# A change to a kernel

A Trainium2 kernel in raw Bass. Each change is traced through the code before it is run; then its result is given, and at the end why.

## The inputs

The reference program's inputs, by name, type and shape:

~~~text
x: float32 [2, 512, 128]
ctx_1024: float32 [2, 154, 128]
mask_BxS2_bk0: bool [2, 154]
mask_BxS_ik0: int32 [2, 512]
L0_xattn_Wq: float32 [32, 128]
L0_xattn_bq: float32 [32]
L0_xattn_Wk: float32 [32, 128]
L0_xattn_bk: float32 [32]
L0_xattn_Wo: float32 [128, 1024]
L0_xattn_bo: float32 [128]
L0_ffn_ln1_w: float32 [128]
L0_ffn_ln1_b: float32 [128]
L0_ffn_ln2_w: float32 [128]
L0_ffn_ln2_b: float32 [128]
L0_ffn_conv_w: float32 [128, 1, 3]
L0_ffn_attn_w: float32 [128, 384]
L0_ffn_proj_w: float32 [128, 128]
L0_ffn_router_w: float32 [128, 4]
L0_ffn_expert_wv: float32 [4, 128, 1024]
L0_ffn_expert_proj: float32 [4, 512, 128]
L1_xattn_Wq: float32 [128, 1024]
L1_xattn_Wkv: float32 [128, 2048]
L1_xattn_Wout: float32 [1024, 128]
L1_xattn_bout: float32 [128]
L1_ffn_Win: float32 [128, 64]
L1_ffn_bin_: float32 [64]
L1_ffn_W1: float32 [64, 16]
L1_ffn_b1: float32 [64, 16]
L1_ffn_W2: float32 [64, 16]
L1_ffn_b2: float32 [64]
L1_ffn_Wout: float32 [64, 128]
L1_ffn_bout: float32 [128]
~~~

## The kernel

This version passes the check below. Parts that the changes do not touch are left out, as marked.

~~~python
from contextlib import ExitStack
import numpy as np
import concourse.bass as bass
from concourse import mybir
F32 = mybir.dt.float32
BF16 = mybir.dt.bfloat16
I32 = mybir.dt.int32
U8 = mybir.dt.uint8
ALU = mybir.AluOpType
ACT = mybir.ActivationFunctionType
AX = mybir.AxisListType
P = 128
B, T, D = 2, 512, 128
QT = T // P
NT = B * QT
KEYS = 154
KM, KR = 128, 26
KPAD = 160
HA, HDA = 8, 4
HB, HDB = 16, 8
HC, HDC = 16, 64
GH = 8
BANK_HEADS = ((0, 3), (3, 6), (6, 8))
UW = GH * KEYS
BLK = GH + GH // 4
E, FF = 4, 512
FC = FF // P
SLOTS = QT + E - 1
NS = B * SLOTS
NEG = -1.0e30
EPS = 1.0e-5
# ... lines 32 to 45 left out
        self.eng, self.sem, self.n = eng, sem, 0
# ... lines 47 to 51 left out
class Carve:
    def __init__(self, tensor):
        self.t, self.at = tensor, 0
    def f32(self, cols, rows=P):
        a = self.t[0:rows, self.at:self.at + cols]
        self.at += cols
        return a
    def bf16(self, cols, rows=P):
        return self.f32(cols // 2, rows).bitcast(BF16)
def program(nc, t_in, out):
    ctx = ExitStack()
    with ctx:
        def sb(name, shape, dt=F32):
            return ctx.enter_context(nc.sbuf_tensor(name, shape, dt))
        def sem(name):
            return ctx.enter_context(nc.semaphore(name))
        X = sb("X", [P, NT, D])
        U = sb("U", [P, NT, D])
        XN = sb("XN", [P, NT, D])
        XT = sb("XT", [P, B, T])
# ... lines 72 to 88 left out
        mraw = sb("mraw", [P, 2, GH])
        umax = sb("umax", [P, 2, GH])
        usum = sb("usum", [P, 3, GH])
        urec = sb("urec", [P, 3, GH])
# ... lines 93 to 101 left out
        slotk = sb("slotk", [P, SLOTS, E - 1])
        lower = sb("lower", [P, 2 * E, E * QT])
        over = sb("over", [P, E, QT])
        sums = sb("sums", [P, 2 * E, E * QT])
# ... lines 106 to 109 left out
        past = sb("past", [P, SLOTS, E - 1])
        slotw = sb("slotw", [P, SLOTS, E - 1])
# ... lines 112 to 114 left out
        rw = sb("rw", [P, E])
        b2r = sb("b2r", [M1, P])
        wout2 = sb("wout2", [P, D])
        WW = sb("WW", [P, GH, D])
        win2 = sb("win2", [P, P])
# ... lines 120 to 126 stand in the diff
        c = Carve(cw)
        wkC = c.f32(HC * HDC)
# ... lines 129 to 135 stand in the diff
        vaug = c.f32(B * QT * HB * 32).rearrange("p (b t h m) -> p b t h m", b=B, t=QT, h=HB)
        yg = c.f32(4 * T).rearrange("p (g q) -> p g q", g=4)
        yn = c.f32(QT * D).rearrange("p (t d) -> p t d", t=QT)
        yT = c.f32(T).rearrange("p (t q) -> p t q", t=QT)
        BIGW = 22000
        big = sb("big", [P, BIGW])
        c = Carve(big)
        Pt = [c.f32(UW).rearrange("p (h k) -> p h k", h=GH) for _ in range(3)]
        PN = [c.f32(BLK * P) for _ in range(2)]
        PT = [c.f32(BLK * P).rearrange("p (n q) -> p n q", n=BLK) for _ in range(2)]
        K4 = c.f32(B * 2 * KEYS).rearrange("p (b j k) -> p b j k", b=B, j=2)
# ... lines 147 to 150 left out
        at = c.at
        wk4, wq4 = c.f32(P), c.f32(P)
        zeroA = big[:, at:c.at]
# ... lines 154 to 157 left out
        mask_words = c.f32(B * KEYS // 4).bitcast(I32)
        masku = mask_words.bitcast(U8).rearrange("p (b k) -> p b k", b=B)
        assert c.at <= BIGW, c.at
        c = Carve(big)
        ks, qs = [], []
        for b in range(B):
            ks.append(c.bf16(HB * T, SHIFT).rearrange("p (h t) -> p h t", h=HB))
            qs.append(c.bf16(HB * T, SHIFT).rearrange("p (h t) -> p h t", h=HB))
        at = c.at
# ... lines 167 to 169 left out
        assert c.at <= BIGW, c.at
        c.at = at
        PTb = c.f32(8 * T).rearrange("p (n q) -> p n q", n=8)
        assert c.at <= BIGW, c.at
        c = Carve(big)
        wv = c.f32(E * 2 * FF).rearrange("p (e n) -> p e n", e=E)
        c.at = HB * T - E * FC * D
        pj = c.f32(E * FC * D).rearrange("p (e f d) -> p e f d", e=E, f=FC)
        c.at = HB * T
# ... lines 179 to 181 left out
        YS = c.f32(B * SLOTS * D).rearrange("p (b s d) -> p b s d", b=B, s=SLOTS)
        assert c.at <= 2 * HB * T
        c.at = 2 * HB * T + 8 * T
        XS = c.f32(SLOTS * D).rearrange("p (s d) -> p s d", s=SLOTS)
        assert c.at <= BIGW, c.at
        XST = [HC2[:].rearrange("p b t -> p (b t)"), HT[:].rearrange("p b t -> p (b t)")]
        c = Carve(big)
        c.at = 3 * UW + 4 * BLK * P
        sT = c.f32(B * T)
        RJ = c.f32(GH * B * T).rearrange("p (j t) -> p j t", j=GH)
        inner = c.f32(2 * B * T).rearrange("p (r t) -> p r t", r=2)
        assert c.at <= BIGW, c.at
        PS = ctx.enter_context(nc.psum_tensor("PS", [P, 8, 512], F32))
        scr_qk = nc.dram_tensor("scr_qk", (B, 2, SPLIT, HB, T), BF16, kind="Internal").ap()
        scr_x = [nc.dram_tensor(f"scr_x{b}", (SLOTS * P, D), F32, kind="Internal").ap() for b in range(B)]
# ... lines 197 to 223 stand in the diff
        zeroed = sem("zeroed")
        zeroedC = sem("zeroedC")
        LNS = ("a", "u", "b", "m", "c", "d")
        ln_var = {n: sem(f"ln_var_{n}") for n in LNS}
        ln_rstd = {n: sem(f"ln_rstd_{n}") for n in LNS}
        ln_norm = {n: sem(f"ln_norm_{n}") for n in LNS}
        ln_turned = {n: sem(f"ln_turned_{n}") for n in LNS if n != "u"}
        ln_T = {n: sem(f"ln_T_{n}") for n in LNS if n != "u"}
        preA_mm, preA_act = sem("preA_mm"), sem("preA_act")
# ... lines 233 to 239 stand in the diff
        unit_norm = {s: sem(f"unit_norm_{s}") for s in "AC"}
        unit_turned = {s: sem(f"unit_turned_{s}") for s in "AC"}
        unit_PT = {s: sem(f"unit_PT_{s}") for s in "AC"}
        tile_mm = {s: sem(f"tile_mm_{s}") for s in "AC"}
        tile_added = {s: sem(f"tile_added_{s}") for s in "AC"}
# ... lines 245 to 249 left out
        stack_ready = [[sem(f"stack_ready{b}_{g}") for g in range(HB // HG)] for b in range(B)]
# ... lines 251 to 275 left out
        UNITS = {"A": NT, "C": 2 * NT}
        PER = {"A": 1, "C": 2}
        LN_BANK = 7
        R_AT, R_COLS = 64, (QT + 1) * E
        Q4_BANK = (2, 7)
        LN_B_BANK = (3, LN_BANK)
# ... lines 282 to 288 stand in the diff
        PART_PIECES = ((0, 1), (3, 4), (2,))
        LAST = 2
        J_JOIN = GH - 2
        J_FIRST = 2
        J_EARLY1 = 4
# ... lines 294 to 302 left out
        SLOT_PARTS = ((0, QT), (QT, SLOTS))
        N_LNM, N_RANK, N_LNC = 2, 3, SLOTS + 4
        U_LNC, U_LND = 2 * QT - 1, 2 * QT + 6
        PREA = [(kind, b, k) for b in range(B) for kind, k in (("vw", 0), ("vw", 1), ("vr", 0))]
# ... lines 307 to 313 left out
        ident = cst[:, 0, :]
# ... lines 315 to 317 left out
        def _(sp):
            i = t_in
            sp.dma_start(ctxT[:, :, 0:KEYS], i["ctxT"]).then_inc(ld_a, 16)
            sp.dma_start(cst[:], i["consts"]).then_inc(ld_cst, 16)
            sp.wait_ge(zeroed, Z_OWN)
# ... lines 323 to 326 left out
            sp.dma_start(mask_words, i["mask_keys"].to_broadcast([P, B * KEYS // 4])).then_inc(ld_mask, 16)
            sp.dma_start(vec[:], i["vec"]).then_inc(ld_vec, 16)
            sp.dma_start(rowv[:], i["rows"].unsqueeze(0).to_broadcast([P, R_N, D])).then_inc(ld_rows, 16)
# ... lines 330 to 332 left out
            sp.dma_start(wqT, i["C_WqT"].rearrange("(c p) d -> p c d", p=P)).then_inc(ld_c, 16)
            sp.wait_ge(zeroed, Z_WOUT)
            for j in range(2):
                sp.dma_start(woutZ[64 * j:64 * j + 64, :, j, :],
                             i["C_Wout"].rearrange("(c j e) o -> j e c o", j=2, e=HDC)[j]).then_inc(ld_c, 16)
# ... lines 338 to 341 left out
            sp.wait_ge(zeroed, Z_SLOT)
            for b in range(B):
                sp.dma_start(scr_x[b].rearrange("(s p) d -> p s d", p=P),
                             zrow[:].unsqueeze(1).to_broadcast([P, SLOTS, D])).then_inc(slots_zeroed, 16)
# ... lines 346 to 348 left out
            sp.wait_ge(tile_mm["A"], NT)
            for b in range(B):
                sp.dma_start(ks[b][SPLIT:SHIFT].rearrange("r h t -> r (h t)").rearrange("r (n p) -> r n p", p=P),
                             onesb[0:3].unsqueeze(1).to_broadcast([3, HB * T // P, P])).then_inc(ones_ready, 16)
            for b in range(B):
                for a in range(3):
                    sp.wait_ge(part_ready[b], a + 1)
                    sp.dma_start(scr_qk[b, 1].rearrange("(x y d) h t -> y (d h) x t", x=3, y=3)[a],
                                 P3[:, 1, a, :].unsqueeze(1).to_broadcast([P, 3, T])).then_inc(scr_written[b], 16)
                    sp.dma_start(scr_qk[b, 0].rearrange("(x y d) h t -> x (d h) y t", x=3, y=3)[a],
                                 P3[:, 0, a, :].unsqueeze(1).to_broadcast([P, 3, T])).then_inc(scr_written[b], 16)
# ... lines 360 to 379 left out
            for b in range(B):
                sp.wait_ge(y_ready, SLOTS * (b + 1))
                sp.dma_start(scr_y[b].rearrange("(s p) d -> p s d", p=P), YS[:, b]).then_inc(slots_stored[b], 16)
            for k, ((lo, hi), _) in enumerate(PIECES):
                sp.wait_ge(ffn_added, k + 1)
                sp.dma_start(out.rearrange("b (t p) d -> p (b t) d", p=P)[:, lo:hi, :], X[:, lo:hi, :]).then_inc(stored, 16)
            sp.wait_ge(stored, 16 * len(PIECES))
        @block.gpsimd
        def _(pool):
            pool.memset(zeroA, 0.0).then_inc(zeroed, 1)
            pool.memset(ctxT[:, :, KEYS:KPAD], 0.0).then_inc(zeroed, 1)
            pool.memset(minus_half[:], -0.5).then_inc(zeroed, 1)
            pool.memset(onesb[:], 1.0).then_inc(zeroed, 1)
            for r in range(2):
                pool.memset(PN[r][:, GH * P:BLK * P], 0.0).then_inc(zeroed, 1)
            pool.wait_ge(zeroed, Z_EARLY)
            def ln_rsqrt(name, seqs=range(B), tiles=None):
                for b in seqs:
                    pool.wait_ge(ln_var[name], b + 1)
                    s = slice(*(tiles or (b * QT, b * QT + QT)))
                    pool.tensor_tensor(rstd[:, s], ve[:, s], minus_half[:, s], ALU.pow).then_inc(ln_rstd[name], 1)
            def unit_norms(st, between={}):
                for u in range(UNITS[st]):
                    if u in between:
                        between[u]()
                    pool.wait_ge(unit_rec[st], u + 1)
                    if u >= 2:
                        pool.wait_ge(unit_turned[st], u - 1)
                    r = urec[:, u % 3, :].unsqueeze(2)
                    pn = PN[u % 2]
                    pool.tensor_tensor(pn[:, 0:GH * P].rearrange("p (h k) -> p h k", h=GH),
                                       Pt[u % 3][:, :, 0:KM], r.to_broadcast([P, GH, KM]), ALU.mult).then_inc(unit_norm[st], 1)
                    pool.tensor_tensor(pn[:, GH * P:BLK * P].rearrange("p (h k) -> p h k", h=GH)[:, :, 0:KR],
                                       Pt[u % 3][:, :, KM:KEYS], r.to_broadcast([P, GH, KR]), ALU.mult).then_inc(unit_norm[st], 1)
# ... lines 414 to 416 left out
            pool.memset(woutZ, 0.0).then_inc(zeroed, 1)
            pool.memset(zrow[:], 0.0).then_inc(zeroed, 1)
            pool.memset(chosen[:], 0.0).then_inc(zeroed, 1)
            pool.iota(fullk[:], [[0, E], [P, QT]], base=0, channel_multiplier=0, allow_small_or_imprecise_dtypes=True).then_inc(zeroed, 1)
            pool.iota(slotk[:], [[1, SLOTS], [0, E - 1]], base=0, channel_multiplier=0, allow_small_or_imprecise_dtypes=True).then_inc(zeroed, 1)
            for s in range(SLOTS):
                pool.memset(slotw[:, s, :], float(E ** s)).then_inc(zeroed, 1)
            for r, base in enumerate((0, -1)):
                pool.iota(lower[:, E * r:E * r + E].rearrange("p r (e k) -> p r e k", e=E), [[-1, E], [1, E], [0, QT]], base=base,
# ... lines 426 to 432 stand in the diff
            pool.wait_ge(tile_mm["A"], NT)
            ln_rsqrt("b", (1,))
            pool.wait_ge(qk_ready, B)
            pool.wait_ge(scr_written[0], 16 * 6)
            pool.tensor_copy(P3[:, :, 0, :], qk).then_inc(part_ready[1], 1)
# ... lines 438 to 463 left out
            pool.memset(PN[0][:, GH * P:BLK * P], 0.0).then_inc(zeroedC, 1)
            def second_blocks():
                pool.wait_ge(unit_norm["C"], 2)
                pool.wait_ge(moe_mm, NS)
                pool.memset(PN[1][:, GH * P:BLK * P], 0.0).then_inc(zeroedC, 1)
# ... lines 469 to 475 left out
        def _(dve):
# ... lines 477 to 494 left out
            def units_A(between={}):
                for u in range(NT + 1):
                    if u < NT:
                        s = PS[:, 0:4, 0:2 * KEYS].rearrange("p g (j k) -> p g j k", j=2)
                        dve.wait_ge(scores_mm["A"], 4 * (u + 1))
                        own(dve.tensor_reduce(mraw[:, u % 2, :].rearrange("p (g j) -> p g j", j=2), s, AX.X, ALU.max))
                        own.wait()
                        own(dve.tensor_scalar(umax[:, u % 2, :], mraw[:, u % 2, :], LEAST, None, ALU.max))
                        own.wait()
                        if u >= 3:
                            dve.wait_ge(unit_norm["A"], 2 * (u - 2))
                        for k in range(2):
                            m = umax[:, u % 2, 4 * k:4 * k + 4].rearrange("p (g j) -> p g j", j=2)
                            dve.scalar_tensor_tensor(
                                Pt[u % 3][:, 4 * k:4 * k + 4, :].rearrange("p (g j) k -> p g j k", j=2), s[:, 2 * k:2 * k + 2], LEAST,
                                m.unsqueeze(3).to_broadcast([P, 2, 2, KEYS]), ALU.max, ALU.subtract).then_inc(unit_shift["A"], 1)
                    if u >= 1:
                        v = u - 1
                        dve.wait_ge(unit_exp["A"], v + 1)
                        dve.reciprocal(urec[:, v % 3, :], usum[:, v % 3, :]).then_inc(unit_rec["A"], 1)
                    if u >= 4:
                        add_tile("A", u - 4)
                    if u in between:
                        between[u]()
            def units(st, bias, between={}):
                op0 = ALU.add
                n_u = UNITS[st]
                for u in range(n_u + 1):
                    if u >= 4 and (u - 4) % PER[st] == PER[st] - 1:
# ... lines 524 to 530 stand in the diff
                        sc = bias(u)
                        own(dve.tensor_scalar(umax[:, u % 2, :], mraw[:, u % 2, :], sc, None, op0))
                    if u >= 1:
                        v = u - 1
                        dve.wait_ge(unit_exp[st], v + 1)
                        dve.reciprocal(urec[:, v % 3, :], usum[:, v % 3, :]).then_inc(unit_rec[st], 1)
                    if u < n_u:
                        own.wait()
                        if u >= 3:
                            dve.wait_ge(unit_norm[st], 2 * (u - 2))
                        for k, (h0, h1) in enumerate(BANK_HEADS):
                            s = PS[:, k, 0:(h1 - h0) * KEYS].rearrange("p (h k) -> p h k", h=h1 - h0)
                            dve.scalar_tensor_tensor(
                                Pt[u % 3][:, h0:h1, :], s, sc,
                                umax[:, u % 2, h0:h1].unsqueeze(2).to_broadcast([P, h1 - h0, KEYS]),
                                op0, ALU.subtract).then_inc(unit_shift[st], 1)
                    if u in between:
                        between[u]()
            def add_tile(st, n):
                dve.wait_ge(tile_mm[st], n + 1)
                dve.tensor_tensor(X[:, n, :], PS[:, OUT_BANK[st], 0:D], X[:, n, :], ALU.add).then_inc(tile_added[st], 1)
            for b in range(B):
                ln_stats("a", X, b, lambda: dve.wait_ge(ld_x[b], 16))
            ln_apply("a", X, XN, 0)
            dve.wait_ge(ld_cst, 16)
            own(dve.tensor_reduce(e4, ident.rearrange("p (g r) -> p r g", g=4)[:, ROW1, :], AX.X, ALU.add))
            dve.wait_ge(wq_mm, 1)
            dve.wait_ge(zeroed, Z_OWN)
            dve.tensor_copy(wq4_own, PS[:, 1, 0:HA * HDA].rearrange("p (g r) -> p g r", g=4)).then_inc(wq_ready, 1)
            dve.wait_ge(ld_own, 16 * 4)
            for g in range(4):
                r = slice(32 * g, 32 * g + 32)
# ... lines 563 to 568 left out
            def keys_by_head():
                dve.wait_ge(k4_mm, 1)
                dve.wait_ge(ld_mask, 16)
                for j in range(2):
                    own(dve.tensor_scalar(K4[:, :, j, :], PS[:, 0, 0:B * KEYS].rearrange("p (b k) -> p b k", b=B),
# ... lines 574 to 595 left out
            def ln_u_stats(b):
                ln_stats("u", X, b, lambda: dve.wait_ge(tile_added["A"], QT * b + QT))
# ... lines 598 to 600 left out
            def convolve(b):
                dve.wait_ge(ln_T["b"], b + 1)
                dve.wait_ge(zeroed, Z_ALL)
# ... lines 604 to 629 left out
            add_tile("A", NT - 3)
            ln_apply("b", U, XN, 0)
            add_tile("A", NT - 2)
            convolve(0)
            add_tile("A", NT - 1)
# ... lines 635 to 653 left out
            def maximum(m):
                b, n = divmod(m, 32)
                hp, qt = divmod(n, QT)
                for heads, bank, mm_done, max_done, count in max_parts(m):
# ... lines 658 to 660 left out
                    dve.tensor_reduce(mB[:, b, h:h + k, qt], PS[:, bank:bank + k, 0:(qt + 1) * P],
                                      AX.X, ALU.max).then_inc(max_done, 1)
# ... lines 663 to 668 left out
            def normalise_outputs(b):
                for qt in range(QT):
# ... lines 671 to 677 left out
                    dve.tensor_tensor(yn[:, qt].rearrange("p (h d) -> p h d", h=HB), yv[:, :, 0:HDB],
                                      rB[:, n % 2, :].unsqueeze(2).to_broadcast([P, HB, HDB]), ALU.mult).then_inc(y_norm, 1)
# ... lines 680 to 688 left out
            def route(b):
# ... lines 690 to 703 left out
                dve.wait_ge(zeroed, Z_ALL)
# ... lines 705 to 729 left out
            def fold_last():
# ... lines 731 to 735 left out
                dve.tensor_tensor(cbias[:], PS[:, LN_BANK, 0:D], rowv[:, R_BOUT2, :], ALU.add).then_inc(cb_ready, 1)
# ... lines 737 to 751 left out
            def add_experts(b):
                dve.wait_ge(gathered[b], 16 * QT)
                s = slice(QT * b, QT * b + QT)
                dve.tensor_tensor(X[:, s, :], X[:, s, :], XN[:, s, :], ALU.add).then_inc(moe_added, 1)
# ... lines 756 to 779 left out
            for n in range(NS):
# ... lines 781 to 790 left out
                elif n == N_LNC:
                    add_experts(0)
                    ln_stats("c", X, 0, lambda: dve.wait_ge(moe_added, 1))
# ... lines 794 to 796 left out
            def ln_c_stats():
                add_experts(1)
                ln_stats("c", X, 1, lambda: dve.wait_ge(moe_added, B))
# ... lines 800 to 808 left out
            units("C", lambda u: rowbias[:, tile(u // 2)], {
# ... lines 810 to 813 left out
                2 * QT + 3: lambda: ln_stats("d", X, 0, lambda: dve.wait_ge(tile_added["C"], QT)),
                2 * QT + 5: ln_d_first})
            def sum_inner(b, js):
# ... lines 817 to 819 left out
                for j in js:
# ... lines 821 to 825 left out
                    dve.wait_ge(relu_ready, GH * b + j + 1)
# ... lines 827 to 832 left out
            def add_last(b):
                for k in PART_PIECES[b]:
                    (lo, hi), bank = PIECES[k]
                    dve.wait_ge(ffn_mm, k + 1)
                    dve.tensor_tensor(X[:, lo:hi, :], PS[:, bank, 0:(hi - lo) * D].rearrange("p (t d) -> p t d", d=D),
                                      X[:, lo:hi, :], ALU.add).then_inc(ffn_added, 1)
            add_tile("C", NT - 2)
            ln_stats("d", X, 1, lambda: dve.wait_ge(tile_added["C"], NT - 1), PARTS[1])
            sum_inner(0, range(1))
            ln_apply("d", X, XN, 1, PARTS[1])
            sum_inner(0, range(1, J_SUM))
            add_tile("C", NT - 1)
            ln_stats("d", X, 2, lambda: dve.wait_ge(tile_added["C"], NT), PARTS[2])
            ln_apply("d", X, XN, 2, PARTS[2])
            sum_inner(0, range(J_SUM, GH))
# ... lines 848 to 851 left out
            sum_inner(1, range(2, GH))
# ... lines 853 to 855 left out
        def _(act):
            def copy(dst, src, scale=1.0):
                return act.activation(dst, src, ACT.Copy, scale=scale)
            def ln_out(name, dst, w=None, bias=None, seqs=range(B)):
                for b in seqs:
                    act.wait_ge(ln_turned[name], b + 1)
                    bank = LN_B_BANK[b] if name == "b" else LN_BANK
                    if w is None:
                        copy(dst[:, b, :], PS[:, bank, :]).then_inc(ln_T[name], 1)
# ... lines 865 to 872 stand in the diff
                        copy(PT[v % 2].rearrange("p n q -> p (n q)"),
                             PS[:, T_BANK[st]:T_BANK[st] + 3, :].rearrange("p k n -> p (k n)")[:, 0:BLK * P]).then_inc(unit_PT[st], 1)
                    if u < UNITS[st]:
                        act.wait_ge(unit_shift[st], SHIFTS[st] * (u + 1))
                        if u >= 3:
                            act.wait_ge(unit_rec[st], u - 2)
                        for h in range(GH):
                            i = act.activation(Pt[u % 3][:, h, :], Pt[u % 3][:, h, :], ACT.Exp,
                                               accum_out=usum[:, u % 3, h:h + 1])
                        i.then_inc(unit_exp[st], 1)
                    if u in between:
                        between[u]()
            def copy_A(m0, m1):
                for m in range(m0, m1):
                    kind, b, k = PREA[m]
                    bank = 4 + m % 3
                    act.wait_ge(preA_mm, m + 1)
                    if kind == "vw":
                        copy(vwAm[:, b, 512 * k:512 * k + 512], PS[:, bank, :]).then_inc(preA_act, 1)
                    else:
                        copy(vwAr[:, b].rearrange("p g o -> p (g o)"), PS[:, bank, 0:2 * D]).then_inc(preA_act, 1)
            def queries_A(b):
                act.wait_ge(s4_ready, 1)
                act.wait_ge(q4_mm, b + 1)
# ... lines 897 to 916 stand in the diff
                    elif kind == "vr":
                        g, b = i
                        copy(vwCr[:, b, g, :], PS[:, bank, 0:D]).then_inc(preC_act, 1)
                    else:
                        copy(XN[:, QT * i:QT * i + QT, :].rearrange("p t d -> p (t d)"), PS[:, bank, :]).then_inc(preC_act, 1)
            x_t = t_in["x"].rearrange("b (t p) d -> p b t d", p=P)
            for b in range(B):
                act.dma_start(X[:, QT * b:QT * b + QT, :], x_t[:, b]).then_inc(ld_x[b], 16)
# ... lines 925 to 927 left out
            ln_out("a", XT, seqs=(0,))
            queries_A(0)
            copy_A(0, 2)
            ln_out("a", XT, seqs=(1,))
# ... lines 932 to 934 left out
            units("A", {0: first_copies, 1: lambda: copy_A(4, len(PREA)),
                        NT: lambda: copy_C(0, F_UNIT[0]),
                        NT + 1: lambda: copy_C(F_UNIT[0], F_UNIT[1])})
            ln1 = (vec[:, V_LN1W:V_LN1W + 1], vec[:, V_LN1B:V_LN1B + 1])
            ln_out("b", HT[:, :, 2:T + 2], *ln1, seqs=(0,))
            copy_C(F_UNIT[1], F_LN)
            ln_out("b", HT[:, :, 2:T + 2], *ln1, seqs=(1,))
# ... lines 942 to 947 stand in the diff
                    copy(v[:, :, HDB:HDB + 1], ones[:, 0:QT * HB].unsqueeze(2)).then_inc(v_ready, 1)
                    copy(v[:, :, HDB + 1:32], ones[:, 0:32 - HDB - 1].unsqueeze(1).to_broadcast([P, QT * HB, 32 - HDB - 1]),
                         0.0).then_inc(v_ready, 1)
            stack_values()
            act.wait_ge(scr_written[B - 1], 16 * 6)
            def turn_outputs(b):
                act.wait_ge(yT_mm, b + 1)
                copy(yT[:].rearrange("p t q -> p (t q)"), PS[:, LN_BANK, :]).then_inc(yT_ready, 1)
            ln2 = (vec[:, V_LN2W:V_LN2W + 1], vec[:, V_LN2B:V_LN2B + 1])
            def slots_out(b, part):
                lo, hi = SLOT_PARTS[part]
                act.wait_ge(slot_turned, len(SLOT_PARTS) * b + part + 1)
                act.activation(XST[b][:, lo * P:hi * P], PS[:, LN_BANK, 0:(hi - lo) * P], ACT.Identity,
                               scale=ln2[0], bias=ln2[1]).then_inc(slot_T, 1)
            def copy_gates(n):
# ... lines 963 to 965 left out
                copy(GT[:, n % 2].rearrange("p f t -> p (f t)"), PS[:, 4, :]).then_inc(gT_ready, 1)
            for n in range(B * 4 * QT * 2):
                s, pair = divmod(n, 2)
# ... lines 969 to 972 left out
                slot = 4 * (s % 2) + 2 * pair
                act.activation(PTb[:, slot:slot + 2, 0:w], PS[:, 2 * pair:2 * pair + 2, 0:w], ACT.Exp,
                               scale=float(HDB) ** -0.5).then_inc(st_exp, 1)
                if n == 2 * S_TAIL + 1:
                    turn_outputs(0)
                if n == 2 * S_LN + 1:
                    ln_out("m", XT, *ln2, seqs=(0,))
# ... lines 980 to 982 left out
            for n in range(NS):
# ... lines 984 to 987 left out
                if n == N_LNM:
                    ln_out("m", XT, *ln2, seqs=(1,))
                if n >= 1:
                    copy_gates(n - 1)
                if n == SLOTS - 1:
                    for part in range(len(SLOT_PARTS)):
# ... lines 994 to 999 stand in the diff
                act.wait_ge(ln_turned["d"], b + 1)
                copy(XT[:].rearrange("p b t -> p (b t)")[:, lo * P:hi * P], PS[:, LN_BANK, 0:(hi - lo) * P]).then_inc(ln_T["d"], 1)
            def inner_input(b):
                lo, hi = PARTS[b]
# ... lines 1004 to 1007 left out
            def inner_units(b, js):
                c = slice(PARTS[b][0] * P, PARTS[b][1] * P)
# ... lines 1010 to 1015 left out
            units("C", {U_LNC - 1: lambda: ln_out("c", XT, seqs=(1,)), U_LND: lambda: ln_d_out(0),
# ... lines 1017 to 1019 left out
            inner_units(0, range(J_EARLY, GH))
# ... lines 1021 to 1023 left out
            inner_units(1, range(J_EARLY1, GH))
            inner_units(2, range(GH))
        @block.tensor
        def _(pe):
            def mm(o, lhsT, rhs, start=True, stop=True):
                return pe.matmul(o, lhsT, rhs, start=start, stop=stop)
            def turn(name, src, seqs=range(B)):
                for b in seqs:
                    bank = LN_B_BANK[b] if name == "b" else LN_BANK
                    pe.wait_ge(ln_norm[name], QT * b + QT)
                    if b:
                        pe.wait_ge(ln_T[name], b)
# ... lines 1036 to 1038 left out
            def weigh_values(st, v, vwm, vwr):
                per = PER[st]
                n, hg = divmod(v, per)
                b = n // QT
                pe.wait_ge(unit_PT[st], v + 1)
                if hg == 0 and n >= 1:
                    pe.wait_ge(tile_added[st], n)
                elif st == "A":
                    pe.wait_ge(q4_ready, B)
                for k in range(BLK):
# ... lines 1049 to 1053 left out
                    i = mm(PS[:, OUT_BANK[st], 0:D], PT[v % 2][:, k, :], w,
                           start=hg == 0 and k == 0, stop=hg == per - 1 and k == BLK - 1)
                if hg == per - 1:
                    i.then_inc(tile_mm[st], 1)
            def turn_weights(st, v):
                pe.wait_ge(unit_norm[st], 2 * v + 2)
                if v >= 1:
                    pe.wait_ge(unit_PT[st], v)
                elif st == "A":
# ... lines 1063 to 1066 left out
                for k in range(BLK):
                    i = pe.transpose(PS[:, T_BANK[st] + k // 4, (k % 4) * P:(k % 4) * P + P],
                                     PN[v % 2][:, k * P:k * P + P], ident)
                i.then_inc(unit_turned[st], 1)
            def units_A(between):
                for u in range(NT + 4):
                    if u < NT:
                        b, t = divmod(u, QT)
                        pe.wait_ge(q4_ready, b + 1)
                        if u >= 1:
                            pe.wait_ge(unit_shift["A"], 2 * u)
                        for g in range(4):
                            r = slice(32 * g, 32 * g + 32)
                            mm(PS[:, g, 0:2 * KEYS], Q4[r, b, t * P:t * P + P], K4[r, b]).then_inc(scores_mm["A"], 1)
                    if u >= 4:
                        weigh_values("A", u - 4, vwAm, vwAr)
                    if 2 <= u <= NT + 1:
# ... lines 1084 to 1108 stand in the diff
                        between[u]()
            def fold_A(m0, m1):
                for m in range(m0, m1):
                    kind, b, k = PREA[m]
                    bank = 4 + m % 3
# ... lines 1114 to 1116 left out
                    if kind == "vw":
                        i = mm(PS[:, bank, :], ctxT[:, b, 0:KM], woT[:, 512 * k:512 * k + 512])
                    else:
                        for h in range(HA):
                            g, j = divmod(h, 4)
                            i = mm(PS[32 * j:32 * j + 32, bank, g * D:g * D + D], ctxT[:, b, KM:KPAD],
                                   woT[:, h * D:h * D + D])
                    i.then_inc(preA_mm, 1)
            def queries_A(b):
                pe.wait_ge(wq_ready, 1)
# ... lines 1127 to 1137 stand in the diff
                        pe.wait_ge(unit_shift["A"], SHIFTS["A"] * NT)
                    if n == F_LATE:
# ... lines 1140 to 1158 stand in the diff
                            q = mm(PS[:, bank, 256 * c:256 * c + 256], vT[:, (2 * g + c) % 4, b * KPAD:b * KPAD + KM],
                                   woutZ[:, 2 * g + c])
                    elif kind == "vr":
                        g, b = i
                        for j in range(4):
                            c = 2 * g + j // 2
                            q = mm(PS[32 * j:32 * j + 32, bank, 0:D], vT[:, c % 4, b * KPAD + KM:b * KPAD + KPAD],
                                   woutZ[:, c, j % 2, :])
                    else:
                        pe.wait_ge(conv_ready, i + 1)
                        for t in range(QT):
                            q = mm(PS[:, bank, t * P:t * P + P], HC2[:, i, t * P:t * P + P], aqkv[:, 4, :])
                    q.then_inc(preC_mm, 1)
            pe.wait_ge(zeroed, Z_CTX)
            pe.wait_ge(ld_a, 32)
            mm(PS[:, 0, 0:B * KEYS], wk4, ctxT[:, :, 0:KEYS]).then_inc(k4_mm, 1)
            pe.wait_ge(ld_cst, 16)
            pe.wait_ge(ld_wq, 16)
            pe.transpose(PS[:, 1, 0:HA * HDA], wqA, ident[0:HA * HDA, 0:HA * HDA]).then_inc(wq_mm, 1)
# ... lines 1178 to 1192 left out
            def queries_keys(b):
# ... lines 1194 to 1196 left out
                else:
                    pe.wait_ge(tile_added["A"], NT)
                for s in range(4):
                    mm(PS[:, 3 + s, :], aqkv[:, s, :], HC2[:, b, :]).then_inc(qkv_mm, 1)
            pe.wait_ge(ld_b, 64)
            queries_keys(0)
            fold_C(F_UNIT[2], F_LN)
            turn("b", XN, (1,))
# ... lines 1205 to 1211 stand in the diff
                pe.wait_ge(*((s1_max, 2 * (64 - M_MERGE)) if b else (s_max, 32)))
                if b:
                    pe.wait_ge(m_split, b)
                pe.transpose(PS[0:HB * QT, 6, 0:P], mB[:, b].rearrange("p h t -> p (h t)"), ident).then_inc(m_turned, 1)
            def scores_for_maximum(m):
                b, n = divmod(m, 32)
                hp, qt = divmod(n, QT)
# ... lines 1219 to 1223 left out
                elif 3 <= m < M_MERGE:
                    pe.wait_ge(s_max, m - 2)
                for heads, bank, mm_done, _, count in max_parts(m):
                    if m > M_MERGE and count > 3:
                        pe.wait_ge(s1_max, count - 3)
                    for j in heads:
                        h = 2 * hp + j
                        o = PS[:, bank + j - heads[0], 0:w]
                        mm(o, qs[b][0:SPLIT, h, qt * P:w], ks[b][0:SPLIT, h, 0:w], stop=False)
                        i = mm(o[:, w - P:w], identb, mask_qk, start=False)
                    i.then_inc(mm_done, 1)
            late = F_LATE
            for m in range(32):
                scores_for_maximum(m)
                if m >= 2 and m % 2 == 0 and late < len(PREC):
# ... lines 1239 to 1241 left out
            for m in range(32, M_MERGE):
                scores_for_maximum(m)
                if m == M_TURN - 1:
                    pe.wait_ge(preC_act, N_PREC)
# ... lines 1246 to 1290 left out
            def logits(b):
                pe.wait_ge(ln_T["m"], b + 1)
# ... lines 1293 to 1304 left out
            def turn_slots(b, part):
                lo, hi = SLOT_PARTS[part]
                if part == 0:
                    pe.wait_ge(slots_loaded[b], 16)
                    pe.wait_ge(cb_ready, 1)
                    pe.wait_ge(ln_T["m"], b + 1)
# ... lines 1311 to 1321 left out
            for s in range(2 * 16):
# ... lines 1323 to 1330 left out
                for pair in range(2):
                    if s >= 1:
                        pe.wait_ge(st_exp, 2 * (s - 1) + pair + 1)
# ... lines 1334 to 1354 left out
                elif s == S_LN + 1:
                    logits(0)
                    pe.wait_ge(b2_ready, 1)
                    mm(PS[:, LN_BANK, 0:D], b2r[:], wout2[0:M1, :]).then_inc(cb_mm, 1)
# ... lines 1359 to 1368 left out
            def gate_half(n):
# ... lines 1370 to 1377 left out
                mm(PS[:, 2 * (n % 2), :], x, wv_flat[:, bass.ds(slot_of[n] * (2 * FF), FF)]).then_inc(hid_mm, 1)
            def value_half(n):
                b, i = divmod(n, SLOTS)
                x = XST[b][:, i * P:i * P + P]
                mm(PS[:, 2 * (n % 2) + 1, :], x, wv_flat[:, bass.ds(slot_of[n] * (2 * FF) + FF, FF)]).then_inc(val_mm, 1)
# ... lines 1383 to 1389 left out
            def project(n):
# ... lines 1391 to 1395 left out
                for f in range(FC):
                    i = mm(PS[:, 5, 0:D], GT[:, n % 2, f, :], pj_flat[:, bass.ds(slot_of[n] * (FC * D) + f * D, D)],
                           start=f == 0, stop=f == FC - 1)
                i.then_inc(moe_mm, 1)
            for n in range(NS):
# ... lines 1401 to 1408 left out
                elif n == N_RANK:
# ... lines 1410 to 1414 left out
                if n == N_LNM:
                    logits(1)
                elif n == SLOTS - 1:
                    load_slots(1)
                    for part in range(len(SLOT_PARTS)):
# ... lines 1420 to 1425 stand in the diff
                project(NS - 2)
# ... lines 1427 to 1432 stand in the diff
                for t in range(hi - lo):
                    i = pe.transpose(PS[:, LN_BANK, t * P:t * P + P], XN[:, lo + t, :], ident)
                i.then_inc(ln_turned["d"], 1)
            def inner_input(b):
                lo, hi = PARTS[b]
                pe.wait_ge(ln_T["d"], b + 1)
                if b == 1:
                    pe.wait_ge(unit_shift["C"], 6 * NT)
                mm(PS[:, S_BANK[b], 0:(hi - lo) * P], win2[:],
                   XT[:].rearrange("p b t -> p (b t)")[:, lo * P:hi * P]).then_inc(s_in_mm, 1)
            def last_outputs(b):
                pe.wait_ge(inner_ready, (GH + 1) * (b + 1))
                for k in PART_PIECES[b]:
                    (lo, hi), bank = PIECES[k]
                    for t in range(lo, hi):
                        i = mm(PS[:, bank, (t - lo) * P:(t - lo) * P + P], inner[:, 0, t * P:t * P + P], wout2[:])
                    i.then_inc(ffn_mm, 1)
# ... lines 1450 to 1456 stand in the diff
                {U_LNC: lambda: turn("c", XN, (1,))})
            turn_d(2)
            inner_input(2)
            last_outputs(0)
            pe.wait_ge(ww_ready, GH)
            (lo, hi), bank = PIECES[LAST]
            for j in range(GH):
                pe.wait_ge(relu_ready, GH * 2 + j + 1)
                i = mm(PS[:, bank, 0:D], RJ[:, j, lo * P:hi * P], WW[:, j, :], start=j == 0, stop=j == GH - 1)
# ... lines 1466 to 1524 left out
~~~

## The check

Each version is built for the chip and then run in the instruction-level simulator with its race detector on. The run must end, and the outputs must be finite and agree with the reference within bounds. A version can fail by a data race, a semaphore race, a deadlock, NaN or inf, wrong values, a read of memory that it has not written, or a refusal by the build. The simulator fills memory that was never written with NaN and refuses most reads of bytes that still belong to an earlier tile.

## Change 1, to the kernel above

~~~diff
--- before.py
+++ after.py
@@ -120,7 +120,9 @@
         cbias = sb("cbias", [P, D])
         aqkv = sb("aqkv", [P, 5, P])
         projw = sb("projw", [P, D])
-        kkC = sb("kkC", [P, B, HC * KEYS])
+        kC = sb("kC", [P, HC // 2, B, KEYS])
+        wqC = sb("wqC", [P, HC // 2, P])
+        qC = sb("qC", [P, 2, GH // 2, P])
         vwCm = sb("vwCm", [P, B, HC * D])
         vwCr = sb("vwCr", [P, B, HC // 4, D])
         cw = sb("cw", [P, 7632])
@@ -129,7 +131,6 @@
         wvC = c.f32(HC * HDC)
         wqT = c.f32(HC * HDC).rearrange("p (c d) -> p c d", c=8)
         woutZ = c.f32(HC * D).rearrange("p (c j o) -> p c j o", c=8, j=2)
-        kz = c.f32(2 * 2 * B * KEYS).rearrange("p (r j n) -> p r j n", r=2, j=2)
         vT = c.f32(4 * B * KPAD).rearrange("p (r n) -> p r n", r=4)
         assert c.at <= 7632
         c = Carve(cw)
@@ -197,27 +198,26 @@
         scr_y = [nc.dram_tensor(f"scr_y{b}", (SLOTS * P, D), F32, kind="Internal").ap() for b in range(B)]
         scr_m = nc.dram_tensor("scr_m", (B, 3, HB * QT * P), BF16, kind="Internal").ap()
         F_UNIT = (3, 6, 9)
-        F_QKV = (14,30)
-        F_LN = 26
-        F_LATE = 32
+        F_QKV = (12, 22)
+        F_LN = 18
+        F_LATE = 24
         def prec_jobs():
             for c in range(HC // 2 + 1):
                 if c < HC // 2:
-                    yield "k", c, 2
-                    yield "v", c, 1
-                if c >= 1:
-                    yield "kk", 2 * c - 2, 1
-                    yield "kk", 2 * c - 1, 1
+                    yield "k", c
+                    yield "v", c
+                if c in (1, 3):
+                    yield "wq", c // 2
                 if c >= 2 and c % 2 == 0:
                     for b in range(B):
-                        yield "vw", (c // 2 - 1, b), 1
-                        yield "vr", (c // 2 - 1, b), 1
+                        yield "vw", (c // 2 - 1, b)
+                        yield "vr", (c // 2 - 1, b)
         PREC = list(prec_jobs())
         def fold_bank(n):
             return n % 3 if n < F_LATE else 6 + n % 2
         for b in range(B):
-            PREC.insert(F_QKV[b], ("xv", b, 1))
-        N_PREC = sum(j[2] for j in PREC)
+            PREC.insert(F_QKV[b], ("xv", b))
+        N_PREC = len(PREC)
         ld_x = [sem(f"ld_x{b}") for b in range(B)]
         ld_a, ld_wq, ld_wo, ld_mask, ld_vec, ld_cst, ld_rows, ld_c, ld_b, ld_moe, ld_d = (sem(n) for n in (
             "ld_a", "ld_wq", "ld_wo", "ld_mask", "ld_vec", "ld_cst", "ld_rows", "ld_c", "ld_b", "ld_moe", "ld_d"))
@@ -233,7 +233,8 @@
         ld_own, k4_mm, k4_ready, wq_mm, wq_ready = sem("ld_own"), sem("k4_mm"), sem("k4_ready"), sem("wq_mm"), sem("wq_ready")
         s4_ready, q4_mm, q4_ready, consts_ready = sem("s4_ready"), sem("q4_mm"), sem("q4_ready"), sem("consts_ready")
         preC_mm, preC_act = sem("preC_mm"), sem("preC_act")
-        scores_mm = {s: sem(f"scores_mm_{s}") for s in "AC"}
+        scores_mm = {"A": sem("scores_mm_A"), "C": [sem(f"scores_mm_C{k}") for k in range(len(BANK_HEADS))]}
+        q_mm, q_ready = sem("q_mm"), sem("q_ready")
         unit_shift = {s: sem(f"unit_shift_{s}") for s in "AC"}
         unit_exp = {s: sem(f"unit_exp_{s}") for s in "AC"}
         unit_rec = {s: sem(f"unit_rec_{s}") for s in "AC"}
@@ -282,7 +283,7 @@
         T_BANK = {"A": 4, "C": 3}
         OUT_BANK = {"A": 7, "C": 6}
         SHIFTS = {"A": 2, "C": 3}
-        Z_OWN, Z_CTX, Z_EARLY, Z_WOUT, Z_SLOT, Z_ALL = 1, 2, 6, 7, 9, 16 + SLOTS
+        Z_OWN, Z_CTX, Z_EARLY, Z_WOUT, Z_SLOT, Z_ALL = 1, 2, 6, 7, 9, 15 + SLOTS
         PARTS = ((0, QT), (QT, NT - 1), (NT - 1, NT))
         S_BANK = (7, 1, 0)
         PIECES = (((0, 2), 2), ((2, 4), 3), ((7, 8), 6), ((4, 6), 4), ((6, 7), 5))
@@ -426,7 +427,6 @@
                           channel_multiplier=0, allow_small_or_imprecise_dtypes=True).then_inc(zeroed, 1)
             pool.memset(ones[:], 1.0).then_inc(zeroed, 1)
             pool.memset(HT[:, :, 0:2], 0.0).then_inc(zeroed, 1)
-            pool.memset(kz, 0.0).then_inc(zeroed, 1)
             unit_norms("A", {NT - 1: lambda: ln_rsqrt("u", (0,))})
             ln_rsqrt("b", (0,))
             ln_rsqrt("u", (1,))
@@ -524,7 +524,7 @@
                         add_tile(st, (u - 4) // PER[st])
                     if u < n_u:
                         for k, (h0, h1) in enumerate(BANK_HEADS):
-                            dve.wait_ge(scores_mm[st], 3 * u + k + 1)
+                            dve.wait_ge(scores_mm[st][k], (h1 - h0) * (u + 1))
                             s = PS[:, k, 0:(h1 - h0) * KEYS].rearrange("p (h k) -> p h k", h=h1 - h0)
                             own(dve.tensor_reduce(mraw[:, u % 2, h0:h1], s, AX.X, ALU.max))
                         own.wait()
@@ -865,8 +865,16 @@
                     else:
                         act.activation(dst[:, b, :], PS[:, bank, :], ACT.Identity,
                                        scale=w, bias=bias).then_inc(ln_T[name], 1)
+            def queries_C(u):
+                act.wait_ge(q_mm, u + 1)
+                if u >= 2:
+                    for k, (h0, h1) in enumerate(BANK_HEADS):
+                        act.wait_ge(scores_mm["C"][k], (h1 - h0) * (u - 1))
+                copy(qC[:, u % 2].rearrange("p c n -> p (c n)"), PS[:, LN_BANK, :]).then_inc(q_ready, 1)
             def units(st, between={}):
                 for u in range(UNITS[st] + 2):
+                    if st == "C" and u + 1 < UNITS[st]:
+                        queries_C(u + 1)
                     if u >= 2:
                         v = u - 2
                         act.wait_ge(unit_turned[st], v + 1)
@@ -897,20 +905,15 @@
                 act.activation(Q4[:, b, :], PS[:, Q4_BANK[b], :], ACT.Identity, scale=s4, bias=b4).then_inc(q4_ready, 1)
             def copy_C(n0, n1):
                 for n in range(n0, n1):
-                    kind, i, _ = PREC[n]
+                    kind, i = PREC[n]
                     act.wait_ge(preC_mm, n + 1)
                     bank = fold_bank(n)
                     if kind == "k":
-                        if n == 0:
-                            act.wait_ge(zeroed, Z_ALL)
-                        for j in range(2):
-                            r = slice(64 * j, 64 * j + 64)
-                            copy(kz[r, i % 2, j, :], PS[r, bank, 0:B * KEYS], float(HDC) ** -0.5).then_inc(preC_act, 1)
+                        copy(kC[:, i].rearrange("p b k -> p (b k)"), PS[:, bank, 0:B * KEYS], float(HDC) ** -0.5).then_inc(preC_act, 1)
+                    elif kind == "wq":
+                        copy(wqC[:, 4 * i:4 * i + 4].rearrange("p c n -> p (c n)"), PS[:, bank, :]).then_inc(preC_act, 1)
                     elif kind == "v":
                         copy(vT[:, i % 4, :], PS[:, bank, 0:B * KPAD]).then_inc(preC_act, 1)
-                    elif kind == "kk":
-                        copy(kkC[:, :, i * KEYS:(i + 1) * KEYS],
-                             PS[:, bank, 0:B * KEYS].rearrange("p (b k) -> p b k", b=B)).then_inc(preC_act, 1)
                     elif kind == "vw":
                         g, b = i
                         copy(vwCm[:, b, 512 * g:512 * g + 512], PS[:, bank, :]).then_inc(preC_act, 1)
@@ -942,6 +945,7 @@
             copy_C(F_LN, len(PREC))
             def stack_values():
                 act.wait_ge(preC_act, N_PREC)
+                act.wait_ge(zeroed, Z_ALL)
                 for b in range(B):
                     v = vaug[:, b].rearrange("p t h m -> p (t h) m")
                     copy(v[:, :, 0:HDB], XN[:, QT * b:QT * b + QT, :].rearrange("p t (h d) -> p (t h) d", h=HB)).then_inc(v_ready, 1)
@@ -994,6 +998,7 @@
                         slots_out(1, part)
                 elif n == N_LNC + 1:
                     ln_out("c", XT, seqs=(0,))
+            queries_C(0)
             copy_gates(NS - 1)
             def ln_d_out(b):
                 lo, hi = PARTS[b]
@@ -1084,25 +1089,43 @@
                         turn_weights("A", u - 2)
                     if u in between:
                         between[u]()
-            def units_C(kk, vwm, vwr, between, scored):
-                n_u, per = UNITS["C"], PER["C"]
+            HEAD_PAIRS = ((0, 3), (2, 7), (4, 1), (6, 5))
+            def queries_C(u):
+                n, hg = divmod(u, PER["C"])
+                b, t = divmod(n, QT)
+                pe.wait_ge(ln_T["c"], b + 1)
+                if u >= 1:
+                    pe.wait_ge(q_ready, u)
+                for c in range(GH // 2):
+                    i = mm(PS[:, LN_BANK, c * P:c * P + P], wqC[:, GH // 2 * hg + c, :], XT[:, b, t * P:t * P + P])
+                i.then_inc(q_mm, 1)
+            def scores_C(u):
+                n, hg = divmod(u, PER["C"])
+                b = n // QT
+                pe.wait_ge(q_ready, u + 1)
+                for k, pair in enumerate(HEAD_PAIRS):
+                    if u >= 1 and k < 2:
+                        pe.wait_ge(unit_shift["C"], 3 * (u - 1) + 2 + k)
+                    for h in pair:
+                        r = slice(64 * (h % 2), 64 * (h % 2) + 64)
+                        bank = h // 3
+                        at = (h - BANK_HEADS[bank][0]) * KEYS
+                        mm(PS[:, bank, at:at + KEYS], qC[r, u % 2, h // 2, :],
+                           kC[r, GH // 2 * hg + h // 2, b, :]).then_inc(scores_mm["C"][bank], 1)
+            def units_C(vwm, vwr, between, scored):
+                n_u = UNITS["C"]
                 for u in range(n_u + 3):
+                    last_of_first = u == 2 * QT - 1
                     if u < n_u:
-                        n, hg = divmod(u, per)
-                        b, t = divmod(n, QT)
-                        if t == 0 and hg == 0:
-                            pe.wait_ge(ln_T["c"], b + 1)
-                        for k, (h0, h1) in enumerate(BANK_HEADS):
-                            w = (h1 - h0) * KEYS
-                            at = hg * UW + h0 * KEYS
-                            o = PS[:, k, 0:w]
-                            if u >= 1:
-                                pe.wait_ge(unit_shift["C"], 3 * (u - 1) + k + 1)
-                            mm(o, XT[:, b, t * P:t * P + P], kk[:, b, at:at + w]).then_inc(scores_mm["C"], 1)
+                        scores_C(u)
                     if u in scored:
                         scored[u]()
+                    if u + 1 < n_u and not last_of_first:
+                        queries_C(u + 1)
                     if u >= 3:
                         weigh_values("C", u - 3, vwm, vwr)
+                    if last_of_first:
+                        queries_C(u + 1)
                     if 2 <= u <= n_u + 1:
                         turn_weights("C", u - 2)
                     if u in between:
@@ -1127,11 +1150,8 @@
                 pe.wait_ge(ln_T["a"], b + 1)
                 mm(PS[:, Q4_BANK[b], :], wq4, XT[:, b, :]).then_inc(q4_mm, 1)
             def fold_C(n0, n1):
-                done = [0]
-                for kind, i, k in PREC:
-                    done.append(done[-1] + k)
                 for n in range(n0, n1):
-                    kind, i, _ = PREC[n]
+                    kind, i = PREC[n]
                     bank = fold_bank(n)
                     if n == 0:
                         pe.wait_ge(ld_c, 80)
@@ -1140,19 +1160,18 @@
                         pe.wait_ge(ln_T["b"], B)
                         pe.wait_ge(qk_ready, B)
                     elif 3 <= n < F_LATE:
-                        pe.wait_ge(preC_act, done[n - 2])
+                        pe.wait_ge(preC_act, n - 2)
                     elif n >= F_LATE + 2:
-                        pe.wait_ge(preC_act, done[n - 1])
-                    if kind == "kk":
-                        pe.wait_ge(preC_act, done[1 + PREC.index(("k", i // 2, 2))])
-                    elif kind in ("vw", "vr"):
-                        pe.wait_ge(preC_act, done[1 + PREC.index(("v", 2 * i[0] + 1, 1))])
+                        pe.wait_ge(preC_act, n - 1)
+                    if kind in ("vw", "vr"):
+                        pe.wait_ge(preC_act, 1 + PREC.index(("v", 2 * i[0] + 1)))
                     if kind == "k":
                         q = mm(PS[:, bank, 0:B * KEYS], wkC[:, i * P:i * P + P], ctxT[:, :, 0:KEYS])
                     elif kind == "v":
                         q = mm(PS[:, bank, 0:B * KPAD], wvC[:, i * P:i * P + P], ctxT[:])
-                    elif kind == "kk":
-                        q = mm(PS[:, bank, 0:B * KEYS], wqT[:, i // 2, :], kz[:, (i // 2) % 2, i % 2, :])
+                    elif kind == "wq":
+                        for c in range(4):
+                            q = pe.transpose(PS[:, bank, c * P:c * P + P], wqT[:, 4 * i + c, :], ident)
                     elif kind == "vw":
                         g, b = i
                         for c in range(2):
@@ -1205,7 +1224,7 @@
             fold_C(F_LN, F_QKV[1])
             queries_keys(1)
             fold_C(F_QKV[1], F_LATE)
-            pe.wait_ge(preC_act, sum(j[2] for j in PREC[:F_LATE]))
+            pe.wait_ge(preC_act, F_LATE)
             pe.wait_ge(qk_ready, B)
             pe.wait_ge(consts_ready, 2)
             def turn_maxima(b):
@@ -1420,6 +1439,7 @@
                         turn_slots(1, part)
                 elif n == N_LNC + 1:
                     turn("c", XN, (0,))
+            queries_C(0)
             pe.wait_ge(g_ready, NS)
             def last_gates():
                 turn_gates(NS - 1)
@@ -1427,6 +1447,7 @@
             def turn_d(b):
                 lo, hi = PARTS[b]
                 pe.wait_ge(ln_norm["d"], hi)
+                pe.wait_ge(q_ready, UNITS["C"])
                 if b:
                     pe.wait_ge(ln_T["d"], b)
                     pe.wait_ge(s_in_ready, 1)
@@ -1450,7 +1471,7 @@
             def second_input():
                 turn_d(1)
                 inner_input(1)
-            units_C(kkC, vwCm, vwCr, {
+            units_C(vwCm, vwCr, {
                 0: last_gates, 1: lambda: project(NS - 1),
                 U_LND: lambda: turn_d(0),
                 2 * NT - 1: lambda: inner_input(0), 2 * NT + 1: second_input},
~~~

### Trace

**1. Hunks.**
- `kkC` gives way to `kC`, `wqC`, `qC`; `kz` leaves the `cw` carve.
- `PREC` rebuilt: no `kk`, two `wq` jobs, one `preC_act` increment each; `F_QKV`, `F_LN`, `F_LATE` = (12, 22), 18, 24.
- `scores_mm["C"]` becomes one semaphore per bank; new `q_mm`, `q_ready`.
- `Z_ALL` 15 + SLOTS; `memset(kz)` removed.
- DVE waits on per-bank score counts.
- ACT: `queries_C` copies bank 7 to `qC`; `copy_C` rewritten; `Z_ALL` wait moves to `stack_values`; `queries_C(0)` added.
- PE: `queries_C` (bank 7), `scores_C` (row tiles 0/64, banks 0–2), `fold_C` waits, `wq` transposes, `turn_d` waits on `q_ready`.

**2. Space.** Removed per partition: 4928 + 1232 words. Added: 2464 + 1024 + 1024 = 4512 words. SBUF shrinks. Net semaphore growth is four.

**3. `zeroed`.** 6 early, woutZ, zrow, chosen (9), two iotas (11), 7 `slotw` (18), 2 `lower` (20), ones, HT (22). 15 + 7 = 22 matches. The old 23 included `kz`. ACT's use of `ones` now sits behind the moved wait.

**4. `PREC`.** Order: k0 v0 k1 v1 wq0 k2 v2 vw vr vw vr k3 (0–11), xv0 (12), v3 13, wq1 14, k4 15, v4 16, vw/vr g1 17–20, k5 21, xv1 22, v5 23, k6 24, v6 25, g2 26–29, k7 30, v7 31, g3 32–35. That gives N_PREC = 36.
- Bank reuse: n%3 needs copy n−3, count n−2; from 26 on, 6 + n%2 needs copy n−2, count n−1. Both match the waits.
- `vT` slot i%4: v4 (copy 16) overwrites slot 0, read by matmuls 7–10; ACT has seen `preC_mm` 17. v6 (25) follows 17–20. The Trainium skill, "PSUM — Partial Sum Buffer", states that matmuls complete in program order.
- xv0 at 12 and xv1 at 22 lie on the same side of `F_LN`/`F_LATE` as before; `queries_keys(1)` still precedes xv1.
- `vaug` aliases `cw`; `stack_values` waits `preC_act` 36, after all transposes of `wqT`.

**5. Values.** `wqT[:, c, :]` is (j e) × d; its transpose is d × (j e). As lhsT against `XT` it gives q of (j e) × tokens. `kC[:, c]` is (j e) × keys, scaled by 1/8. Rows 64j select head 2c + j; chunk 4·hg + h//2 gives head 8·hg + h. Offsets `at` are 0, 154, 308, ending at 462 ≤ 512. Both operands start at the same partition, 0 or 64. `kC` and `wqC` are complete before C: PE waits `preC_act` N_PREC at M_TURN − 1.

**6. Score banks against DVE.** Issue order of heads 0,3,2,7,4,1,6,5; banks 0,1,0,2,1,0,2,1; rows 0,64,0,64,0,64,0,64. For u ≥ 1: k = 0 waits `unit_shift` 3(u−1)+2 (banks 0, 1 freed), and k = 1 waits 3(u−1)+3 before bank 2 is written. u = 1: 2, 3; u = 15: 44, 45. Increments per unit are 3, 3, 2, matching `(h1 - h0) * (u + 1)`. DVE reads a bank only after all its heads.

**7. Two row tiles in one bank.** Bank 0 receives h0, h2 (row tile 0) and h1 (row tile 64); bank 1 h3, h5 (64) and h4 (0); bank 2 h7 (64) and h6 (0). The Trainium skill, "PSUM — Partial Sum Buffer", says different row tiles must not access one bank at once, that software must synchronise them, and that this raises a collision. Does anything separate them? Adjacent matmuls always differ in bank, so the only question is the distance-3 pairs:
- h2 (position 2, row 0) and h1 (position 5, row 64) in bank 0, with h7 (64) and h4 (0) between;
- h3 (1) and h4 (4), h4 (4) and h5 (7) in bank 1;
- h7 (3) and h6 (6) in bank 2.

No semaphore lies between any pair; the `unit_shift` waits concern DVE only. An indirect argument exists: h4 shares h2's row tile and h1 starts after h4. The Trainium skill, "TensorE: Matmul & The Clock Gate", gives in-order start and end and concurrency across row groups, but does not say that a same-tile successor starts only after the earlier PSUM write has drained; it describes drain overlapping the next fill. The old code used one K = 128 matmul per bank, and `units_A` gives each row tile its own bank g. This access stays open.

**8. `qC` slots.** ACT `queries_C(u)` writes slot u%2 after `scores_mm` (h1−h0)(u−1), i.e. unit u−2 done. PE reads after `q_ready` u+1. PE rewrites bank 7 after `q_ready` u. ACT in iteration u waits `q_mm` u+2, which PE issues in its iteration u after `scores_C(u)`, for u other than 7 needing only `unit_shift` of u−1 from DVE. DVE's need for `unit_exp` u−2 is met by ACT's earlier iteration. No cycle forms.

**9. Bank 7, other users.**
- `queries_C(0)`: waits `ln_T["c"]` 1. Slot transposes for b = 1 (n = 6) precede `turn("c")` at n = 12, whose visible waits do not include `slot_T`; that order is unchanged.
- u = 7: `scores_C(7)` waits `q_ready` 8, so queries 7 are copied; then `turn("c", XN, (1,))` writes bank 7. ACT's `ln_out("c")` runs in `between[6]`, after its `queries_C(7)`, and before `queries_C(8)`. PE `queries_C(8)` waits `ln_T["c"]` 2. ACT at iteration 6 needs `unit_turned` 5 (PE iteration 6) and `unit_shift` 21, both earlier. `ln_norm["c"]` comes from DVE lines 800–813, left out.
- `turn_d(0)` at u = 14 waits `q_ready` 16: ACT `queries_C(15)` opens iteration 14, needs `q_mm` 16 (PE iteration 14, earlier). `ln_d_out(0)` follows in `between[14]`. Closed.
- `ln_d_out(0)` overwrites `XT` tiles 0–3, last read by `queries_C(7)`; covered by `ln_turned["d"]`. Part 1 overwrites tiles 4–6 behind `q_ready` 16.
- `inner_input(0)` on bank 7 waits `ln_T["d"]` 1.

**10. MoE tail.** ACT's `queries_C(0)` precedes `copy_gates(13)`; PE issues its `queries_C(0)` before `g_ready` NS and `last_gates`, so `q_mm` 1 does not depend on that copy. `scores_C(0)` writes banks 0–2 behind `g_ready` NS as before. Bank 4/5 users at u = 0, 1 keep their left-out waits.

**11. Weighing.** Counts, values, slots and bank 7 hand-overs all close on quoted lines, and no deadlock appears. The one new access without a semaphore is step 7: writes from row tiles 0 and 64 into one bank, three matmuls apart, on every unit from u = 0. The spacing by `HEAD_PAIRS` keeps neighbours in different banks, and a same-tile matmul always sits between the pair, which together with in-order completion may suffice. That is an ordering by distance, though, not the synchronisation the skill requires. The forecast leans to a reported PSUM bank conflict, with a pass the close alternative.

Verdict before the run: it fails with a data race (chance of passing: 45 in 100).

### Result

The version failed with a data race.

~~~text
PsumBankConflict: PSUM bank conflict (core 0): PE WRITE(PS) and the earlier PE WRITE(PS) both use PSUM bank 1, partitions 0-31, and nothing orders them: the earlier instruction is PE instruction #1189 and engine PE is only synchronized with PE instructions through #1187. PSUM collision: two Tensor Engine matmuls from different row tiles (stationary operands at SBUF partitions 64 and 0, tiling mode 64x128) write the same PSUM bank quadrant (partitions 0-127 and 0-127) without ordering. The PE array runs different row tiles of one tiling mode concurrently; on trn2 this is NRT error 1004 (PSUM_COLLISION) at 4 or more fp32 columns per matmul and silently wrong sums at 1-2 columns.
Prior Instruction I-4460 :  PE Matmult out=[dt.float32@PS_set+512:[[4096, 128], [1, 154]]] in=[dt.float32@kC_set+158004:[[2464, 64], [1, 154]], dt.float32@qC_set+65664:[[1024, 64], [1, 128]]] start_tensor_calc=True stop_tensor_calc=True tile_size=(64, 128) tile_position=(64, 0)  update:S[scores_mm_C1]++1
Current Instruction I-4463 :  PE Matmult out=[dt.float32@PS_set+666:[[4096, 128], [1, 154]]] in=[dt.float32@kC_set+616:[[2464, 64], [1, 154]], dt.float32@qC_set+256:[[1024, 64], [1, 128]]] start_tensor_calc=True stop_tensor_calc=True tile_size=(64, 128) tile_position=(0, 0)  update:S[scores_mm_C1]++1
~~~

## Trying a fix

Step 7 found it. In unit 0 the earlier I-4460 is h3 (`tile_position` (64, 0), PS+512) and the current I-4463 is h4 ((0, 0), PS+666), both in bank 1. PE waits on `scores_mm["C"]` can order every change of row tile within a unit in all three banks.

~~~diff
--- before.py
+++ after.py
@@ -1104,4 +1104,5 @@
                 b = n // QT
                 pe.wait_ge(q_ready, u + 1)
+                written = [(h1 - h0) * u for h0, h1 in BANK_HEADS]
                 for k, pair in enumerate(HEAD_PAIRS):
                     if u >= 1 and k < 2:
@@ -1111,4 +1112,7 @@
                         bank = h // 3
                         at = (h - BANK_HEADS[bank][0]) * KEYS
+                        if k >= 2:
+                            pe.wait_ge(scores_mm["C"][bank], written[bank])
+                        written[bank] += 1
                         mm(PS[:, bank, at:at + KEYS], qC[r, u % 2, h // 2, :],
                            kC[r, GH // 2 * hg + h // 2, b, :]).then_inc(scores_mm["C"][bank], 1)
~~~

Before h4, h1, h6 and h5 the waits are 3u+1, 3u+2, 2u+1 and 3u+2, exactly the earlier increments of banks 1, 0, 2 and 1. Only h2 goes without, on h0's row tile. Each uncounted increment follows its wait, and the counted matmuls are already issued, so no cycle or semaphore race arises. Between units `unit_shift` orders the banks. The risk is a hidden fault in bank 7 hand-overs or left-out lines. Chance of passing: 80 in 100.

The patched version passed the check.

The patched version passed the check, which confirms the four waits in `scores_C` and showed no second fault; it was not run on a chip. They cure the fault: each one orders a change of row tile within a bank. None is surplus, and `units_A` needs none. "Only h2 goes without" is false: h0, h3 and h7, the first writes to their banks, wait on no `scores_mm["C"]` count either. Matmuls of different row tiles that write different banks may still overlap: the wait before h4 covers h3 but not h7, which writes bank 2 from row tile 64.

## Why change 1 failed

The rule is in the Trainium skill, "PSUM — Partial Sum Buffer": different row tiles must not access one bank at once, and software must synchronise them. `bank = h // 3` puts heads of both parities, and so both row tiles, into every bank. The earlier kernel wrote each bank with one full-row matmul.

The skill reports error 1004 for such overlapping writes. Whether a gap of three matmuls overlaps on a chip was not run.

The trace in hindsight. Step 7 decided it: it listed the reported pair as having no semaphore between. The failing run settles its open doubt for the checker: spacing of three matmuls is no ordering. Its "the only question is the distance-3 pairs" is too narrow, since h0 (position 0, row 0) and h1 (position 5, row 64) also share bank 0; the wait before h1 covers both h0 and h2.

Step 2 is false in counting the 1232 words of `kz` as removed: `kz` was carved from `cw`, which stays `[P, 7632]`. SBUF still shrinks, by 4928 − 4512 = 416 words per partition. Step 11 overstates in saying that the bank 7 hand-overs all close on quoted lines.

Steps 9 and 10 rested on left-out lines (`ln_norm["c"]`, `slot_T`, banks 4 and 5). The patched version leaves that code as it was, and its pass showed no fault there.

To carry over. When a full-row matmul is split into matmuls on different row tiles, here with operands that start at partitions 0 and 64, list row tile, PSUM bank and written quadrants for each one. Two row tiles of one tiling mode must not write one bank in the same 32-partition quadrant unordered: separate banks, an explicit drain, or a wait which implies that the earlier matmul has completed, directly as on `scores_mm["C"]` or through another engine as on `unit_shift`, cures it; the checker does not accept issue distance.
